# Grouped convolution, context add, linear layer with routed LoRA, bias and residual

A Trainium2 kernel in raw Bass, and a series of changes to it. Each change is traced through the code, then its result is given.

The kernel runs 32 tiles; each is convolved on PE, gets a context row added, and goes through a 2048-wide linear layer in four output chunks plus a LoRA term weighted by a softmax over the active adapters. Operands are scaled by powers of two and split into fp16 high parts, made by ACT except for `zcat`, and low parts, made by DVE; the split weights stay in `W16`, where they overwrite the raw fp32 weights `LAG` slots behind. Convolution uses the PSUM banks `C`, routing uses `Z` and `Z1`, the chunks use `Y`, and DVE adds each chunk and each LoRA product into the residual in `xres`, from which SP stores the result. The first two tiles are interleaved with weight preparation in straight-line code, and later tiles, except the last two, run in a loop of two tiles per trip. Counting semaphores order the engines: `w_hi` and `w_lo` for weights, `y_done` and `y_free` for chunks, `l_done` and `l_free` for LoRA products, `x_hi` and `x_lo` for the input.

## The inputs

The reference program's inputs, by name, type and shape:

~~~text
x: float32 [32, 128, 2048]
cond_128: float32 [32, 128]
fside_S_0: float32 [128]
L0_cond_weight: float32 [128, 32, 9]
L0_cond_c_weight: float32 [128, 128]
L0_ffn_W_base: float32 [2048, 2048]
L0_ffn_b_base: float32 [2048]
L0_ffn_lora_A: float32 [16, 8, 2048]
L0_ffn_lora_B: float32 [16, 2048, 8]
L0_ffn_router_W: float32 [16, 2048]
L0_ffn_router_b: float32 [16]
L0_ffn_domain_prior: float32 [16]
L0_ffn_active: int32 [4]
~~~

## The kernel

This version passes the check below. Parts that the changes do not touch are left out, as marked.

~~~python
from contextlib import ExitStack
import concourse.bass as bass
from concourse import mybir
ALU = mybir.AluOpType
ACT = mybir.ActivationFunctionType
AX = mybir.AxisListType
F32 = mybir.dt.float32
F16 = mybir.dt.float16
BF16 = mybir.dt.bfloat16
I32 = mybir.dt.int32
ABSMAX = bass.bass_isa.ReduceOp.absmax
P = 128
N = 32
L = 2048
O = 2048
G = 4
CG = 32
K = 9
R = 4
M = L // R
TAP = K + R - 1
OC = 512
NOC = O // OC
KB = L // P
MB = M // P
E = 16
EA = 4
RK = 8
ZR = EA * RK
ZC = ZR + EA
SCALING = 16.0 / 8.0
EPS = 1e-12
EXPONENT = 0x7F800000
TOP = 2.0 ** 13
UNTOP = 2.0 ** -14
FLOOR = 2.0 ** -40
LAG = 4
HUGE = 3e38
START_C = 2
START_Y = NOC
SM_STEPS = 14
def adaln_ffn(nc, xc, xr, wconv, ctx_w, bias, cw, wt, loraA, routerW, loraB, b_base, router_bp, active, out):
    ctx_rows = nc.dram_tensor("ctx_rows", (N, P), F32).ap()
    with ExitStack() as ctx:
        def sb(name, shape, dt):
            return ctx.enter_context(nc.sbuf_tensor(name, shape, dt))
        def sem(name):
            return ctx.enter_context(nc.semaphore(name))
        W16 = sb("W16", [P, (NOC * KB + LAG) * 2 * OC], F16)
        W32 = W16[:, :].bitcast(F32)
        xf = sb("xf", [P, G, M], F32)
        xh = sb("xh", [P, 2, G, M + 2], F16)
        hs = sb("hs", [P, 2, OC], F32)
        h16 = sb("h16", [P, 2, 2, KB, P], F16)
        T16 = sb("T16", [P, 2, G, TAP * CG], F16)
        A16 = sb("A16", [P, KB, 2 * ZC], F16)
        B16 = sb("B16", [3 * ZR, O], F16)
        biasb = sb("biasb", [P, O], F32)
        xres = sb("xres", [P, 2, O], F32)
# ... lines 60 to 63 left out
        zT = sb("zT", [P, 2, P], F16)
        sc = sb("sc", [P, 2, 8], F32)
        tmp = sb("tmp", [P, 8], F32)
        yinv = sb("yinv", [P, 2, 8], F32)
        cst = sb("cst", [P, 16], F32)
        cmx = sb("cmx", [P, 16], F32)
        wmx = sb("wmx", [P, NOC, KB], F32)
        junk = sb("junk", [P, 2, OC], BF16)
        wam = sb("wam", [P, NOC, 2], F32)
# ... lines 73 to 103 left out
        Y = [ctx.enter_context(nc.psum_tensor(f"Y{i}", [P, OC], F32)) for i in range(NOC)]
        C = [ctx.enter_context(nc.psum_tensor(f"C{i}", [P, OC], F32)) for i in range(2)]
        Z = ctx.enter_context(nc.psum_tensor("Z", [P, OC], F32))
        Z1 = ctx.enter_context(nc.psum_tensor("Z1", [P, OC], F32))
        Q = Z1[:, :].bitcast(F16)
# ... lines 109 to 171 left out
        z_done = sem("z_done")
        l_undo = sem("l_undo")
        first_undo = sem("first_undo")
        sm_step = sem("sm_step")
        sm_exp = sem("sm_exp")
        z_ready = sem("z_ready")
        z_turned = sem("z_turned")
        zT_ready = sem("zT_ready")
        y_done = sem("y_done")
        l_done = sem("l_done")
        l_free = sem("l_free")
        biased = sem("biased")
        y_free = sem("y_free")
        out_done = sem("out_done")
        block = ctx.enter_context(nc.Block())
        FIRST = [(0, 0), (1, 0), (0, 1), (1, 1), (0, 2), (1, 2), (0, 3), (1, 3)]
        L_FIRST = [C[0], C[1], Z, C[0], C[1], Z, Y[0], Y[1]]
        L_BANK = [C[0], C[1], C[0], Z]
        MAX_QUARTERS = [2, 2, 1, 1]
        B_BANK = [Y[1], Z1, Y[2], Y[3]]
        def wslot(oc, kb, half):
            at = ((oc * KB + kb) * 2 + half) * OC
            return W16[:, at:at + OC]
        def wraw(oc, kb, n=1):
            at = (oc * KB + kb + LAG) * OC
            return W32[:, at:at + n * OC]
        @block.sync
        def _(sp):
            def load_ctx(n):
                row = ctx_rows[n:n + 1, :] if isinstance(n, int) else ctx_rows[bass.ds(n, 1), :]
                sp.dma_start(ctxb[:, :], row.partition_broadcast(P)).then_inc(c_in, 16)
            def load_x(n):
                sp.wait_ge(x_hi, n)
                sp.wait_ge(x_lo, n)
                sp.dma_start(xf[:, :, :], xc[n]).then_inc(x_in, 16)
                load_ctx(n)
            def load_res(n, b):
                sp.dma_start(xres[:, b, :], xr[n]).then_inc(xr_in[b], 16)
            def load_w(oc):
                for q in range(4):
                    sp.dma_start(wraw(oc, 4 * q, 4), wt[oc, :, q * 4 * OC:(q + 1) * 4 * OC]).then_inc(in_W[oc][q], 16)
            sp.dma_start(cw_sb, cw).then_inc(in_cw, 16)
            sp.dma_start(xf[:, :, :], xc[0]).then_inc(x_in, 16)
# ... lines 215 to 224 left out
            sp.dma_start(B_raw, loraB).then_inc(in_B, 16)
            sp.dma_start(biasb[:, :], b_base.partition_broadcast(P)).then_inc(in_b, 16)
            load_w(1)
            load_w(2)
            load_res(0, 0)
            sp.wait_ge(b_picked, NOC)
            sp.wait_ge(b_max, 1)
            load_res(1, 1)
            load_x(2)
# ... lines 234 to 236 left out
            for t in range(2):
                sp.wait_ge(y_free, START_Y + 7 + t)
                sp.wait_ge(l_free, NOC * (t + 1))
                sp.wait_ge(biased, t + 1)
                for oc in range(NOC):
                    sp.dma_start(out[t, :, oc * OC:(oc + 1) * OC], xres[:, t, oc * OC:(oc + 1) * OC]).then_inc(out_done, 16)
                sp.wait_ge(out_done, 64 * (t + 1))
                load_res(t + 2, t)
            load_x(4)
            def store(t, b, oc):
                if oc < NOC - 1:
                    sp.wait_ge(l_free, 4 * t + oc + 1)
                else:
                    sp.wait_ge(y_free, 4 * t + oc + 1 + START_Y)
                sp.dma_start(out[t, :, oc * OC:(oc + 1) * OC], xres[:, b, oc * OC:(oc + 1) * OC]).then_inc(out_done, 16)
            def tile(t, b, more_x, more_res):
                store(t, b, 0)
                store(t, b, 1)
                if more_x:
                    load_x(t + 3)
                store(t, b, 2)
                store(t, b, 3)
                if more_res:
                    sp.wait_ge(out_done, 64 * (t + 1))
                    load_res(t + 2, b)
# ... lines 262 to 269 left out
        def _(pool):
# ... lines 271 to 278 left out
            def all_max(oc):
                pool.wait_ge(w_max, oc + 1)
                nc.gpsimd.partition_all_reduce(wam[:, oc, 1:2], wam[:, oc, 0:1], P, ABSMAX).then_inc(w_allmax, 1)
                pool.wait_ge(w_allmax, oc + 1)
            pool.wait_ge(c_max, 1)
            nc.gpsimd.partition_all_reduce(cmx[:, 8:11], cmx[:, 0:3], P, ABSMAX).then_inc(c_allmax, 1)
            pool.wait_ge(c_allmax, 1)
            pool.wait_ge(x_max, 1)
# ... lines 287 to 292 left out
            pool.wait_ge(a_max, 1)
            nc.gpsimd.partition_all_reduce(cmx[:, 11:13], cmx[:, 3:5], P, ABSMAX).then_inc(a_allmax, 1)
            pool.wait_ge(a_allmax, 1)
            pool.wait_ge(b_max, 1)
            nc.gpsimd.partition_all_reduce(cmx[:, 13:14], cmx[:, 5:6], P, ABSMAX).then_inc(b_allmax, 1)
            pool.wait_ge(b_allmax, 1)
            for oc in range(1, NOC):
# ... lines 300 to 305 left out
        def _(act):
# ... lines 307 to 312 left out
            act.dma_start(ctx_rows, ctxn).then_inc(ctx_stored, 16)
            def split_x(n, b):
                act.wait_ge(x_scale, n + 1)
                nc.scalar.activation(xh[:, 0, :, 1:M + 1], xf[:, :, :], ACT.Copy, scale=sc[:, b, 1:2]).then_inc(x_hi, 1)
            def split_h(n, b, mb):
                act.wait_ge(bank_free, 4 * n + mb + 1 + START_C)
                nc.scalar.activation(h16[:, b, 0, 4 * mb:4 * mb + 4, :].rearrange("p k c -> p (k c)"), hs[:, mb % 2, :],
                                     ACT.Copy, scale=sc[:, b, 2:3]).then_inc(h_hi, 1)
            def split_w(oc, kbs):
                act.wait_ge(w_scale, oc + 1)
                for kb in kbs:
                    if oc * KB + kb >= LAG:
                        act.wait_ge(w_lo, oc * KB + kb - LAG + 1)
                    nc.scalar.activation(wslot(oc, kb, 0), wraw(oc, kb), ACT.Copy, scale=wsc[:, oc, 0:1]).then_inc(w_hi, 1)
            summed = [0]
            def sum_w(oc, qs):
                for q in qs:
                    act.wait_ge(in_W[oc][q], 16)
                    for kb in range(4 * q, 4 * q + 4):
                        summed[0] += 1
                        if summed[0] > 2:
                            act.wait_ge(w_sum, summed[0] - 2)
                        nc.scalar.activation(junk[:, summed[0] % 2, :], wraw(oc, kb), ACT.Abs,
                                             accum_out=wmx[:, oc, kb:kb + 1]).then_inc(w_sum, 1)
            def exp(t):
                act.wait_ge(sm_step, SM_STEPS * t + 4)
                nc.scalar.activation(sm[:, 8:12], sm[:, 0:4], ACT.Exp, bias=sm[:, 4:5], accum_out=sm[:, 12:13]).then_inc(sm_exp, 1)
            def copy_zT(t, b, turned):
                act.wait_ge(z_turned, turned)
                nc.scalar.copy(zT[:, b, :], Q[:, b * P:(b + 1) * P]).then_inc(zT_ready, 1)
            act.wait_ge(c_scale, 1)
            act.wait_ge(in_T, 16 * R)
            nc.scalar.activation(T16[:, 0, :, :], T32, ACT.Copy, scale=cst[:, 0:1]).then_inc(t_hi, 1)
            split_x(0, 0)
            act.wait_ge(prior_ready, 1)
            nc.scalar.activation(rbp[0:E, 2:3], rbp[0:E, 1:2], ACT.Ln).then_inc(log_ready, 1)
            act.wait_ge(ctx_stored, 16)
            split_h(0, 0, 0)
            split_h(0, 0, 1)
            sum_w(0, range(MAX_QUARTERS[0], 4))
            split_h(0, 0, 2)
            split_h(0, 0, 3)
            split_w(0, range(KB))
            split_x(1, 1)
            act.wait_ge(a_picked, 3)
            for i in range(2):
                nc.scalar.copy(AT32[:, i * KB // 2:(i + 1) * KB // 2, :],
                               Y[i + 1][:, 0:KB // 2 * ZC].rearrange("p (k c) -> p k c", c=ZC)).then_inc(a_left, 1)
            sum_w(1, range(MAX_QUARTERS[1], 3))
            act.wait_ge(a_scale, 1)
            nc.scalar.activation(A16[:, :, 0:ZR], AT32[:, :, 0:ZR], ACT.Copy, scale=cst[:, 3:4]).then_inc(a_hi, 1)
            nc.scalar.activation(A16[:, :, ZR:ZC], AT32[:, :, ZR:ZC], ACT.Copy, scale=cst[:, 4:5]).then_inc(a_hi, 1)
            act.wait_ge(t_lo, 1)
            split_h(1, 1, 0)
            split_h(1, 1, 1)
            split_h(1, 1, 2)
            split_h(1, 1, 3)
            act.wait_ge(b_picked, NOC)
            act.wait_ge(b_scale, 1)
            for oc in range(NOC):
                nc.scalar.activation(B16[:, oc * OC:(oc + 1) * OC], B_BANK[oc][0:3 * ZR, :], ACT.Copy,
                                     scale=cst[0:3 * ZR, 5:6]).then_inc(b_hi, 1)
            sum_w(1, [3])
            exp(0)
            split_w(1, range(KB))
            sum_w(2, range(MAX_QUARTERS[2], 3))
            exp(1)
            sum_w(2, [3])
            split_w(2, range(KB))
            sum_w(3, range(MAX_QUARTERS[3], 3))
            copy_zT(0, 0, 2)
            copy_zT(1, 1, 2)
            sum_w(3, [3])
            split_w(3, range(3 * KB // 4))
            split_x(2, 0)
            split_w(3, range(3 * KB // 4, KB))
            for mb in range(MB):
                split_h(2, 0, mb)
            split_x(3, 1)
            def tile(t, b, conv, split):
                exp(t)
                if conv:
                    split_h(t + 1, 1 - b, 0)
                    split_h(t + 1, 1 - b, 1)
                copy_zT(t, b, t + 1)
                if conv:
                    split_h(t + 1, 1 - b, 2)
                    split_h(t + 1, 1 - b, 3)
                if split:
                    split_x(t + 2, b)
            with act.Fori(2, N - 2, 2) as t:
                for b in range(2):
                    tile(t + b, b, True, True)
            tile(N - 2, 0, True, False)
            tile(N - 1, 1, False, False)
        @block.vector
        def _(dve):
            step = [0]
            def link(ins):
                step[0] += 1
                ins.then_inc(dve_link, 1)
                dve.wait_ge(dve_link, step[0])
            nc.vector.memset(cmx[:, :], FLOOR).then_inc(y_free, START_Y)
            nc.vector.memset(tmp[:, :], 0.0).then_inc(bank_free, START_C)
            dve.wait_ge(in_act, 16)
            link(nc.vector.tensor_copy(actf[:, 0, :], acti[:, :]))
            link(nc.vector.tensor_scalar(actf[:, 1, :], actf[:, 0, :], 0.0, float(E), ALU.is_lt, ALU.mult))
            link(nc.vector.tensor_tensor(actf[:, 2, :], actf[:, 0, :], actf[:, 1, :], ALU.add))
            link(nc.vector.tensor_scalar(actf[:, 3, :], actf[:, 2, :], 0.0, float(E - 1), ALU.max, ALU.min))
            dve.wait_ge(iotas, 2)
            link(nc.vector.tensor_scalar(jrow[:, :], actf[:, 3, :], float(RK), None, ALU.mult))
# ... lines 424 to 433 left out
            nc.vector.tensor_scalar(selr[:, :], actf[:, 3, :], pcol[:, 0:1], None, ALU.is_equal).then_inc(sel_ready, 1)
            def max_x(n):
                dve.wait_ge(x_in, 16 * (n + 1))
                nc.vector.tensor_reduce(amx[:, 0:1], xf[:, :, :], AX.XY, ALU.max, apply_absolute_value=True).then_inc(x_max, 1)
            SCALE_STEPS = 5
            def scale_x(n, b):
                def wait(k):
                    dve.wait_ge(scale_step, SCALE_STEPS * n + k)
                if not (isinstance(n, int) and n == 0):
                    dve.wait_ge(h_lo, 4 * n)
                dve.wait_ge(x_allmax, n + 1)
                nc.vector.tensor_scalar(sc[:, b, 0:1], amx[:, 1:2], FLOOR, None, ALU.max).then_inc(scale_step, 1)
                wait(1)
                nc.vector.tensor_scalar(tmp[:, 0:1].bitcast(I32), sc[:, b, 0:1].bitcast(I32), EXPONENT, EXPONENT,
                                        ALU.bitwise_and, ALU.bitwise_xor)
                nc.vector.tensor_scalar(tmp[:, 1:2].bitcast(I32), sc[:, b, 0:1].bitcast(I32), EXPONENT, None, ALU.bitwise_and)
                nc.vector.tensor_scalar(tmp[:, 2:3], sc[:, b, 0:1], cmx[:, 10:11], cmx[:, 9:10], ALU.mult, ALU.add).then_inc(scale_step, 1)
                wait(2)
                nc.vector.tensor_scalar(tmp[:, 3:4].bitcast(I32), tmp[:, 2:3].bitcast(I32), EXPONENT, EXPONENT,
                                        ALU.bitwise_and, ALU.bitwise_xor)
                nc.vector.tensor_scalar(sc[:, b, 4:5].bitcast(I32), tmp[:, 2:3].bitcast(I32), EXPONENT, None, ALU.bitwise_and)
                nc.vector.tensor_scalar(sc[:, b, 1:2], tmp[:, 0:1], TOP, None, ALU.mult)
                nc.vector.tensor_scalar(tmp[:, 4:5], tmp[:, 1:2], UNTOP, cst[:, 8:9], ALU.mult, ALU.mult).then_inc(scale_step, 1)
                wait(3)
                nc.vector.tensor_scalar(sc[:, b, 3:4], tmp[:, 3:4], TOP, None, ALU.mult).then_inc(scale_step, 1)
                nc.vector.tensor_scalar(tmp[:, 5:6], sc[:, b, 1:2], cst[:, 0:1], None, ALU.mult).then_inc(scale_step, 1)
                wait(5)
                nc.vector.tensor_tensor(sc[:, b, 2:3], tmp[:, 4:5], sc[:, b, 3:4], ALU.mult).then_inc(x_scale, 1)
            def split_x(n, b):
                dve.wait_ge(x_hi, n + 1)
                nc.vector.scalar_tensor_tensor(out=xh[:, 1, :, 1:M + 1], in0=xf[:, :, :], scalar=sc[:, b, 1:2],
                                               in1=xh[:, 0, :, 1:M + 1], op0=ALU.mult, op1=ALU.subtract).then_inc(x_lo, 1)
            def scale_ctx(n):
                dve.wait_ge(c_in, 16 * (n + 1))
                nc.vector.tensor_scalar(ctxs[:, :], ctxb[:, :], tmp[:, 5:6], None, ALU.mult).then_inc(ctx_scaled, 1)
            def stage_h(n, mb):
                if mb >= 2 or not (isinstance(n, int) and n == 0):
                    dve.wait_ge(h_lo, 4 * n + mb - 1)
                if mb == 0:
                    dve.wait_ge(ctx_scaled, n + 1)
                dve.wait_ge(conv_done, 4 * n + mb + 1)
                nc.vector.tensor_tensor(hs[:, mb % 2, :].rearrange("p (r g c) -> p r g c", r=R, g=G),
                                        C[mb % 2][:, :].rearrange("p (g r c) -> p r g c", r=R, g=G),
                                        ctxs[:, :].rearrange("p (o g c) -> p o g c", o=1, g=G).to_broadcast([P, R, G, CG]),
                                        ALU.add).then_inc(bank_free, 1)
            def split_h(n, b, mb):
                dve.wait_ge(h_hi, 4 * n + mb + 1)
                nc.vector.scalar_tensor_tensor(out=h16[:, b, 1, 4 * mb:4 * mb + 4, :].rearrange("p k c -> p (k c)"), in0=hs[:, mb % 2, :],
                                               scalar=sc[:, b, 2:3], in1=h16[:, b, 0, 4 * mb:4 * mb + 4, :].rearrange("p k c -> p (k c)"),
                                               op0=ALU.mult, op1=ALU.subtract).then_inc(h_lo, 1)
            def conv_half(n, b, half):
                for mb in (2 * half, 2 * half + 1):
                    stage_h(n, mb)
                for mb in (2 * half, 2 * half + 1):
                    split_h(n, b, mb)
            def make_scales(lo, hi):
                link(nc.vector.tensor_scalar(cmx[:, 8 + lo:8 + hi], cmx[:, 8 + lo:8 + hi], FLOOR, None, ALU.max))
                nc.vector.tensor_scalar(cst[:, lo:hi].bitcast(I32), cmx[:, 8 + lo:8 + hi].bitcast(I32), EXPONENT, EXPONENT,
                                        ALU.bitwise_and, ALU.bitwise_xor)
                link(nc.vector.tensor_scalar(cst[:, 8 + lo:8 + hi].bitcast(I32), cmx[:, 8 + lo:8 + hi].bitcast(I32), EXPONENT, None,
                                             ALU.bitwise_and))
                nc.vector.tensor_scalar(cst[:, 8 + lo:8 + hi], cst[:, 8 + lo:8 + hi], UNTOP, None, ALU.mult)
                return nc.vector.tensor_scalar(cst[:, lo:hi], cst[:, lo:hi], TOP, None, ALU.mult)
            def max_w(oc, qs):
                for q in qs:
                    dve.wait_ge(in_W[oc][q], 16)
                    nc.vector.tensor_reduce(wmx[:, oc, 4 * q:4 * q + 4], wraw(oc, 4 * q, 4).rearrange("p (k o) -> p k o", k=4), AX.X,
                                            ALU.max, apply_absolute_value=True).then_inc(w_qmax, 1)
            def scale_w(oc):
                maxed = sum(MAX_QUARTERS[0:oc + 1])
                dve.wait_ge(w_qmax, maxed)
                dve.wait_ge(w_sum, KB // 4 * (4 * (oc + 1) - maxed))
                nc.vector.tensor_reduce(wam[:, oc, 0:1], wmx[:, oc, :], AX.X, ALU.max).then_inc(w_max, 1)
                dve.wait_ge(w_allmax, oc + 1)
                link(nc.vector.tensor_scalar(wam[:, oc, 1:2], wam[:, oc, 1:2], FLOOR, None, ALU.max))
                nc.vector.tensor_scalar(wsc[:, oc, 0:1].bitcast(I32), wam[:, oc, 1:2].bitcast(I32), EXPONENT, EXPONENT,
                                        ALU.bitwise_and, ALU.bitwise_xor)
                link(nc.vector.tensor_scalar(wsc[:, oc, 1:2].bitcast(I32), wam[:, oc, 1:2].bitcast(I32), EXPONENT, None,
                                             ALU.bitwise_and))
                nc.vector.tensor_scalar(wsc[:, oc, 1:2], wsc[:, oc, 1:2], UNTOP, UNTOP, ALU.mult, ALU.mult)
                nc.vector.tensor_scalar(wsc[:, oc, 0:1], wsc[:, oc, 0:1], TOP, None, ALU.mult).then_inc(w_scale, 1)
            def low_w(oc, kbs):
                dve.wait_ge(w_scale, oc + 1)
                for kb in kbs:
                    dve.wait_ge(w_hi, oc * KB + kb + 1)
                    nc.vector.scalar_tensor_tensor(out=wslot(oc, kb, 1), in0=wraw(oc, kb), scalar=wsc[:, oc, 0:1],
                                                   in1=wslot(oc, kb, 0), op0=ALU.mult, op1=ALU.subtract).then_inc(w_lo, 1)
# ... lines 521 to 524 left out
            dve.wait_ge(ctx_left, 1)
            nc.vector.tensor_reduce(cmx[0:N, 1:2], ctxn, AX.X, ALU.max, apply_absolute_value=True).then_inc(c_max, 1)
            dve.wait_ge(c_allmax, 1)
            make_scales(0, 3).then_inc(c_scale, 1)
            dve.wait_ge(c_scale, 1)
            scale_x(0, 0)
            dve.wait_ge(in_rb, 16)
            nc.vector.tensor_scalar(rbp[0:E, 1:2], rbp[0:E, 1:2], EPS, None, ALU.add).then_inc(prior_ready, 1)
            dve.wait_ge(t_hi, 1)
            nc.vector.scalar_tensor_tensor(out=T16[:, 1, :, :], in0=T32, scalar=cst[:, 0:1],
                                           in1=T16[:, 0, :, :], op0=ALU.mult, op1=ALU.subtract).then_inc(t_lo, 1)
            scale_ctx(0)
            split_x(0, 0)
            dve.wait_ge(log_ready, 1)
            link(nc.vector.tensor_tensor(rbp[0:E, 3:4], rbp[0:E, 2:3], rbp[0:E, 0:1], ALU.add))
            link(nc.vector.memset(rpbc, 0.0))
            nc.vector.tensor_scalar(rpbc, rpbc, rbp[0:E, 3:4], None, ALU.add).then_inc(rpb_ready, 1)
            max_w(0, range(MAX_QUARTERS[0]))
            conv_half(0, 0, 0)
            stage_h(0, 2)
            stage_h(0, 3)
            scale_w(0)
            split_h(0, 0, 2)
            split_h(0, 0, 3)
            low_w(0, range(KB // 2))
            max_x(1)
            low_w(0, range(KB // 2, 3 * KB // 4))
            scale_x(1, 1)
            scale_ctx(1)
            low_w(0, range(3 * KB // 4, KB))
            split_x(1, 1)
            dve.wait_ge(a_left, 2)
            nc.vector.tensor_reduce(cmx[:, 3:4], AT32[:, :, 0:ZR], AX.XY, ALU.max, apply_absolute_value=True)
            nc.vector.tensor_reduce(cmx[:, 4:5], AT32[:, :, ZR:ZC], AX.XY, ALU.max, apply_absolute_value=True).then_inc(a_max, 1)
            dve.wait_ge(in_B, 16)
            link(nc.vector.tensor_reduce(picks[:, 1:2], B_raw, AX.X, ALU.max, apply_absolute_value=True))
            nc.vector.tensor_scalar(cmx[:, 5:6], picks[:, 1:2], HUGE, picks[:, 0:1], ALU.min, ALU.mult).then_inc(b_max, 1)
            dve.wait_ge(a_allmax, 1)
            make_scales(3, 5).then_inc(a_scale, 1)
            stage_h(1, 0)
            stage_h(1, 1)
            dve.wait_ge(b_allmax, 1)
            make_scales(5, 6).then_inc(b_scale, 1)
            dve.wait_ge(bias4_made, 1)
            nc.vector.tensor_copy(bias4[:, :], Z[:, 0:EA]).then_inc(bias4_left, 1)
            split_h(1, 1, 0)
            stage_h(1, 2)
            split_h(1, 1, 1)
            dve.wait_ge(a_hi, 2)
            nc.vector.scalar_tensor_tensor(out=A16[:, :, ZC:ZC + ZR], in0=AT32[:, :, 0:ZR], scalar=cst[:, 3:4],
                                           in1=A16[:, :, 0:ZR], op0=ALU.mult, op1=ALU.subtract).then_inc(a_lo, 1)
            nc.vector.scalar_tensor_tensor(out=A16[:, :, ZC + ZR:2 * ZC], in0=AT32[:, :, ZR:ZC], scalar=cst[:, 4:5],
                                           in1=A16[:, :, ZR:ZC], op0=ALU.mult, op1=ALU.subtract).then_inc(a_lo, 1)
            stage_h(1, 3)
            split_h(1, 1, 2)
            split_h(1, 1, 3)
            for oc in range(NOC):
                o = slice(oc * OC, (oc + 1) * OC)
                dve.wait_ge(b_hi, oc + 1)
                nc.vector.scalar_tensor_tensor(out=B16[ZR:2 * ZR, o], in0=B_BANK[oc][ZR:2 * ZR, :], scalar=cst[ZR:2 * ZR, 5:6],
                                               in1=B16[ZR:2 * ZR, o], op0=ALU.mult, op1=ALU.subtract).then_inc(b_lo, 1)
            max_w(1, range(MAX_QUARTERS[1]))
            scale_w(1)
            def softmax(t, b, bank=Z):
                def wait(k):
                    dve.wait_ge(sm_step, SM_STEPS * t + k)
                if not (isinstance(t, int) and t == 0):
                    dve.wait_ge(z_ready, t)
                dve.wait_ge(z_done, t + 1)
                nc.vector.tensor_scalar(yinv[:, b, 4:5], sc[:, b, 4:5], cst[:, 12:13], UNTOP, ALU.mult, ALU.mult)
                zb = bank[:, 0:2 * ZC]
                nc.vector.tensor_copy(zs[:, ZC:2 * ZC], zb[:, ZC:2 * ZC]).then_inc(sm_step, 1)
                wait(1)
                nc.vector.tensor_tensor(zs[:, 0:ZC], zb[:, 0:ZC], zs[:, ZC:2 * ZC], ALU.add).then_inc(sm_step, 1)
                wait(2)
                nc.vector.scalar_tensor_tensor(out=sm[:, 0:4], in0=zs[:, ZR:ZC], scalar=yinv[:, b, 4:5], in1=bias4[:, :],
                                               op0=ALU.mult, op1=ALU.add).then_inc(sm_step, 1)
                wait(3)
                nc.vector.tensor_reduce(sm[:, 4:5], sm[:, 0:4], AX.X, ALU.max, negate=True).then_inc(sm_step, 1)
                dve.wait_ge(sm_exp, t + 1)
                nc.vector.reciprocal(sm[:, 13:14], sm[:, 12:13]).then_inc(sm_step, 1)
                wait(5)
                nc.vector.tensor_scalar(sm[:, 16:20], sm[:, 8:12], sm[:, 13:14], cst[:, 11:12], ALU.mult, ALU.mult).then_inc(sm_step, 1)
                wait(6)
                nc.vector.tensor_tensor(zr[:, :].rearrange("p (j r) -> p j r", j=EA), zs[:, 0:ZR].rearrange("p (j r) -> p j r", j=EA),
                                        sm[:, 16:20].rearrange("p (j o) -> p j o", o=1).to_broadcast([P, EA, RK]), ALU.mult).then_inc(sm_step, 1)
                wait(7)
                nc.vector.tensor_reduce(sm[:, 20:21], zr[:, :], AX.X, ALU.max, apply_absolute_value=True).then_inc(sm_step, 1)
                wait(8)
                nc.vector.tensor_scalar(sm[:, 21:22], sm[:, 20:21], FLOOR, None, ALU.max).then_inc(sm_step, 1)
                wait(9)
                nc.vector.tensor_scalar(sm[:, 22:23].bitcast(I32), sm[:, 21:22].bitcast(I32), EXPONENT, EXPONENT,
                                        ALU.bitwise_and, ALU.bitwise_xor).then_inc(sm_step, 1)
                nc.vector.tensor_scalar(sm[:, 23:24].bitcast(I32), sm[:, 21:22].bitcast(I32), EXPONENT, None, ALU.bitwise_and).then_inc(sm_step, 1)
                wait(10)
                nc.vector.tensor_scalar(sm[:, 24:25], sm[:, 22:23], TOP, None, ALU.mult).then_inc(sm_step, 1)
                wait(11)
                nc.vector.tensor_scalar(sm[:, 25:26], sm[:, 23:24], UNTOP, cst[:, 13:14], ALU.mult, ALU.mult).then_inc(sm_step, 1)
                wait(12)
                nc.vector.tensor_scalar(zcat[:, b, 0:2 * ZR].rearrange("p (n c) -> p n c", n=2),
                                        zr[:, :].rearrange("p (o c) -> p o c", o=1).to_broadcast([P, 2, ZR]), sm[:, 24:25], None,
                                        ALU.mult).then_inc(sm_step, 1)
                wait(14)
                nc.vector.tensor_scalar(yinv[:, b, 5:6], sm[:, 25:26], sc[:, b, 4:5], UNTOP * SCALING, ALU.mult, ALU.mult).then_inc(l_undo, 1)
                nc.vector.scalar_tensor_tensor(out=zcat[:, b, 2 * ZR:3 * ZR], in0=zr[:, :], scalar=sm[:, 24:25],
                                               in1=zcat[:, b, 0:ZR], op0=ALU.mult, op1=ALU.subtract).then_inc(z_ready, 1)
            def leave(t, b, oc, bank, done):
                dve.wait_ge(y_done, done)
                nc.vector.scalar_tensor_tensor(out=xres[:, b, oc * OC:(oc + 1) * OC], in0=bank[:, :], scalar=yinv[:, b, oc:oc + 1],
                                               in1=xres[:, b, oc * OC:(oc + 1) * OC], op0=ALU.mult, op1=ALU.add).then_inc(y_free, 1)
            def add_lora(t, b, oc, bank):
                dve.wait_ge(l_done, 4 * t + oc + 1)
                nc.vector.scalar_tensor_tensor(out=xres[:, b, oc * OC:(oc + 1) * OC], in0=bank[:, :], scalar=yinv[:, b, 5:6],
                                               in1=xres[:, b, oc * OC:(oc + 1) * OC], op0=ALU.mult, op1=ALU.add).then_inc(l_free, 1)
            def add_bias(b):
                nc.vector.tensor_tensor(xres[:, b, :], xres[:, b, :], biasb[:, :], ALU.add).then_inc(biased, 1)
            def first_undo_scales(oc):
                dve.wait_ge(w_scale, oc + 1)
                for t in range(2):
                    nc.vector.tensor_scalar(yinv[:, t, oc:oc + 1], wsc[:, oc, 1:2], sc[:, t, 4:5], None, ALU.mult).then_inc(first_undo, 1)
            def leave_first(i):
                t, oc = FIRST[i]
                dve.wait_ge(first_undo, 2 * (oc + 1))
                leave(t, t, oc, Y[i % NOC], i + 1)
            def add_lora_first(k):
                add_lora(k // NOC, k // NOC, k % NOC, L_FIRST[k])
            dve.wait_ge(padded, 4)
            softmax(0, 0)
            low_w(1, range(KB))
            max_w(2, range(MAX_QUARTERS[2]))
            softmax(1, 1, Z1)
            scale_w(2)
            for oc in range(3):
                first_undo_scales(oc)
            dve.wait_ge(xr_in[0], 16)
            dve.wait_ge(xr_in[1], 16)
            leave_first(0)
            leave_first(1)
            low_w(2, range(KB))
            leave_first(2)
            max_w(3, range(MAX_QUARTERS[3]))
            leave_first(3)
            max_x(2)
            scale_w(3)
            first_undo_scales(3)
            dve.wait_ge(first_undo, 2 * NOC)
            scale_x(2, 0)
            scale_ctx(2)
            low_w(3, range(KB // 3))
            leave_first(4)
            dve.wait_ge(y_free, START_Y + 3)
            add_lora_first(0)
            add_lora_first(1)
            dve.wait_ge(y_free, START_Y + 5)
            add_lora_first(2)
            low_w(3, range(KB // 3, KB))
            split_x(2, 0)
            leave_first(5)
            for k in (3, 4, 5):
                add_lora_first(k)
            dve.wait_ge(l_free, 4)
            leave_first(6)
            dve.wait_ge(y_free, START_Y + 6)
            add_lora_first(6)
            add_lora_first(7)
            conv_half(2, 0, 0)
            conv_half(2, 0, 1)
            dve.wait_ge(in_b, 16)
            dve.wait_ge(y_free, START_Y + 7)
            add_bias(0)
            max_x(3)
            scale_x(3, 1)
            scale_ctx(3)
            dve.wait_ge(l_free, 8)
            leave_first(7)
            split_x(3, 1)
            dve.wait_ge(y_free, START_Y + 8)
            add_bias(1)
            def tile(t, b, conv, split):
                dve.wait_ge(l_free, 4 * t)
                nc.vector.tensor_scalar(yinv[:, b, 0:4], wsc[:, :, 1], sc[:, b, 4:5], None, ALU.mult)
                softmax(t, b)
                if conv:
                    conv_half(t + 1, 1 - b, 0)
                if split:
                    max_x(t + 2)
                dve.wait_ge(xr_in[b], 8 * (t - b) + 16)
                add_bias(b)
                dve.wait_ge(biased, t + 1)
                leave(t, b, 0, Y[0], 4 * t + 1)
                if conv:
                    conv_half(t + 1, 1 - b, 1)
                leave(t, b, 1, Y[1], 4 * t + 2)
                dve.wait_ge(y_free, 4 * t + 1 + START_Y)
                add_lora(t, b, 0, L_BANK[0])
                if split:
                    scale_x(t + 2, b)
                    scale_ctx(t + 2)
                    split_x(t + 2, b)
                leave(t, b, 2, Y[2], 4 * t + 3)
                dve.wait_ge(y_free, 4 * t + 3 + START_Y)
                for oc in range(1, NOC):
                    add_lora(t, b, oc, L_BANK[oc])
                dve.wait_ge(l_free, 4 * t + 4)
                leave(t, b, 3, Y[3], 4 * t + 4)
            with dve.Fori(2, N - 2, 2) as t:
                for b in range(2):
                    tile(t + b, b, True, True)
            tile(N - 2, 0, True, False)
            tile(N - 1, 1, False, False)
        @block.tensor
        def _(pe):
            def conv(n, mb, free):
                pe.wait_ge(bank_free, free)
                for g in range(G):
                    o = C[mb % 2][:, g * P:(g + 1) * P]
                    for a in range(3):
                        for xp, wp in ((0, 0), (0, 1), (1, 0)):
                            mm = nc.tensor.matmul(o, xh[:, xp, g, mb * P + 2 - a:mb * P + 2 - a + P],
                                                  T16[:, wp, g, a * P:(a + 1) * P],
                                                  start=(a == 0 and xp == 0 and wp == 0), stop=(a == 2 and xp == 1))
                mm.then_inc(conv_done, 1)
            def z_products(b, kb, zbank):
                zb = zbank[:, 0:2 * ZC]
                nc.tensor.matmul(zb, h16[:, b, 0, kb, :], A16[:, kb, :], start=kb == 0, stop=False)
                return nc.tensor.matmul(zb[:, 0:ZC], h16[:, b, 1, kb, :], A16[:, kb, 0:ZC], start=False, stop=kb == KB - 1)
# ... lines 751 to 763 left out
            def turn(b, ready):
                pe.wait_ge(z_ready, ready)
                nc.tensor.transpose(Q[:, b * P:(b + 1) * P], zcat[:, b, :], ident[:, :]).then_inc(z_turned, 1)
            def lora(b, oc, bank):
                nc.tensor.matmul(bank[:, :], zT[0:3 * ZR, b, :], B16[:, oc * OC:(oc + 1) * OC], start=True, stop=True).then_inc(l_done, 1)
            pe.wait_ge(in_ctx, 32)
            pe.wait_ge(padded, 1)
# ... lines 771 to 774 left out
            def picked(kb):
                return Y[1 + kb // 8][:, (kb % 8) * ZC:(kb % 8 + 1) * ZC]
            def pick_a(kbs):
                for kb in kbs:
                    mm = nc.tensor.matmul(picked(kb)[:, 0:ZR], A_raw[:, kb * P:(kb + 1) * P], sel[:, 0:ZR], start=True, stop=True)
                mm.then_inc(a_picked, 1)
# ... lines 781 to 794 left out
            def first(i, fresh=False):
                t, oc = FIRST[i]
                if i >= NOC:
                    pe.wait_ge(y_free, i + 1)
                products(t, oc, Y[i % NOC], fresh=fresh, zbank=Z1 if i == 1 else None)
            pe.wait_ge(h_lo, 4)
# ... lines 801 to 816 left out
            first(1)
            pe.wait_ge(b_lo, NOC)
            first(2, fresh=True)
            first(3)
# ... lines 821 to 824 left out
            def lora_first(k):
                if k >= 3:
                    pe.wait_ge(l_free, k - 2)
                lora(k // NOC, k % NOC, L_FIRST[k])
            for k in (0, 1, 2):
# ... lines 830 to 833 left out
            first(6, fresh=True)
            pe.wait_ge(y_free, START_Y + 6)
            for k in (6, 7):
                lora_first(k)
            pe.wait_ge(x_lo, 3)
            pe.wait_ge(l_free, 5)
            for mb in range(MB):
                conv(2, mb, 2 * MB + mb + 1)
            first(7)
            def tile(t, b, more):
                def chunk(oc):
                    pe.wait_ge(y_free, 4 * t + oc + 1)
                    products(b, oc, Y[oc], zbank=Z if oc == 0 else None)
                pe.wait_ge(h_lo, 4 * (t + 1))
                pe.wait_ge(l_free, 4 * t)
                chunk(0)
                if more:
                    pe.wait_ge(x_lo, t + 2)
                    conv(t + 1, 0, 4 * (t + 1) + 1)
                    conv(t + 1, 1, 4 * (t + 1) + 2)
                chunk(1)
                turn(b, t + 1)
                if more:
                    conv(t + 1, 2, 4 * (t + 1) + 3)
                    conv(t + 1, 3, 4 * (t + 1) + 4)
                pe.wait_ge(zT_ready, t + 1)
                if more:
                    pe.wait_ge(bank_free, START_C + 4 * (t + 1) + 3)
                lora(b, 0, L_BANK[0])
                chunk(2)
                if more:
                    pe.wait_ge(bank_free, START_C + 4 * (t + 1) + 4)
                lora(b, 1, L_BANK[1])
                pe.wait_ge(l_free, 4 * t + 1)
                lora(b, 2, L_BANK[2])
                lora(b, 3, L_BANK[3])
                chunk(3)
# ... lines 871 to 875 left out
_OUT = (N, P, L)
def kernel(**inputs):
# ... lines 878 to 898 left out
    args = [nc.dram_tensor(k, v.shape, mybir.dt.from_np(v.dtype), kind="ExternalInput").ap() for k, v in arrays.items()]
    args.append(nc.dram_tensor("out", _OUT, F32, kind="ExternalOutput").ap())
# ... lines 901 to 903 left out
~~~

## The check

Each version is built for the chip and then run in the instruction-level simulator with its race detector on. The run must end, and the outputs must be finite and agree with the reference within bounds. A version can fail by a data race (a PSUM bank conflict among them), a semaphore race, a deadlock, NaN or inf, wrong values, a read of memory that it has not written, or a refusal by the build. The simulator fills memory that was never written with NaN and refuses most reads of bytes that still belong to an earlier tile.

## Change 1, to the kernel above

~~~diff
--- before.py
+++ after.py
@@ -187,7 +187,7 @@
         FIRST = [(0, 0), (1, 0), (0, 1), (1, 1), (0, 2), (1, 2), (0, 3), (1, 3)]
         L_FIRST = [C[0], C[1], Z, C[0], C[1], Z, Y[0], Y[1]]
         L_BANK = [C[0], C[1], C[0], Z]
-        MAX_QUARTERS = [2, 2, 1, 1]
+        MAX_QUARTERS = [2, 1, 2, 1]
         B_BANK = [Y[1], Z1, Y[2], Y[3]]
         def wslot(oc, kb, half):
             at = ((oc * KB + kb) * 2 + half) * OC
@@ -695,10 +695,12 @@
             max_x(3)
             scale_x(3, 1)
             scale_ctx(3)
+            split_x(3, 1)
+            add_lora_first(6)
+            leave_first(7)
+            dve.wait_ge(y_free, START_Y + 8)
+            add_lora_first(7)
             dve.wait_ge(l_free, 8)
-            leave_first(7)
-            split_x(3, 1)
-            dve.wait_ge(y_free, START_Y + 8)
             add_bias(1)
             def tile(t, b, conv, split):
                 dve.wait_ge(l_free, 4 * t)
~~~

The change sets MAX_QUARTERS to [2, 1, 2, 1] and, ahead of add_bias(1), places split_x(3, 1), add_lora_first(6), leave_first(7) and add_lora_first(7) with y_free and l_free waits. Two things are to be checked: whether max_w and sum_w together match the counts scale_w waits for, and whether every L_FIRST product enters xres, and is counted in l_free, exactly once.

DVE maxes 2, 1, 2 and 1 quarters and ACT sums the other 2, 3, 2 and 3. `scale_w` asks `w_qmax` for 2, 3, 5, 6 and `w_sum` for 8, 20, 28, 40, which are exactly the running totals. The first place holds.

Outside the hunk, `add_lora_first(6)` and `add_lora_first(7)` still follow `dve.wait_ge(y_free, START_Y + 6)`, ahead of `conv_half(2, 0, 0)`. The added lines call both again. The first pair already brings `l_free` to 8, and `conv_half(2, 0, 1)` brings `h_lo` to 12. PE's tile 2 asks for `h_lo` 12, `l_free` 8 and, in `chunk(0)`, `y_free` 9, reached at `leave_first(4)`. So PE may write `Y[0]` once `conv_half(2, 0, 1)` is done.

The repeated `add_lora_first(6)` reads `L_FIRST[6]`, which is `Y[0]`, and waits only for `l_done` 7, true since its first run. Nothing orders that read against PE's writes: a data race, and on one PSUM bank a collision the chip does not arbitrate. The doubled LoRA terms in `xres` and the two extra counts in `l_free` are further faults.

Verdict: it fails with a data race.

Result: the version failed with a data race.

~~~text
PsumBankConflict: PSUM bank conflict (core 0): DVE READ(Y0) and the earlier PE WRITE(Y0) both use PSUM bank 0, partitions 0-31, and nothing orders them: the earlier instruction is PE instruction #950 and engine DVE is only synchronized with PE instructions through #881. Two engines may not access one 2048-byte PSUM bank within the same 32-partition quadrant at the same time, reads included and whether or not their bytes overlap (here partitions 0-127 on PE and 0-127 on DVE): the bank is one single-ported RAM per partition and the hardware does not arbitrate. On trn2 the NEFF runs to completion and NRT reports TRAINIUM_NC_ERROR_TYPE_PSUM_COLLISION (NRT_EXEC_COMPLETED_WITH_ERR, code 1004), a colliding read can return corrupted data and a colliding Activation or DVE write is mostly dropped; measured for every pairing of a PE write, an Activation read or write and a DVE read or write in one block, clean across quadrants and across banks. Order the two with a semaphore wait, or put them on different banks. (neuron-cc's scheduler fences such pairs, in a pass concourse does not run; Tile serializes the accesses to each PSUM bank.)
[cut]
~~~

## Change 2, to the kernel above

~~~diff
--- before.py
+++ after.py
@@ -187,7 +187,7 @@
         FIRST = [(0, 0), (1, 0), (0, 1), (1, 1), (0, 2), (1, 2), (0, 3), (1, 3)]
         L_FIRST = [C[0], C[1], Z, C[0], C[1], Z, Y[0], Y[1]]
         L_BANK = [C[0], C[1], C[0], Z]
-        MAX_QUARTERS = [2, 2, 1, 1]
+        MAX_QUARTERS = [2, 1, 2, 1]
         B_BANK = [Y[1], Z1, Y[2], Y[3]]
         def wslot(oc, kb, half):
             at = ((oc * KB + kb) * 2 + half) * OC
~~~

The change sets MAX_QUARTERS to [2, 1, 2, 1], so ACT sums one more quarter of the second weight chunk and DVE maxes one more of the third. Two things are to be checked: whether max_w and sum_w together fill all of wmx for each chunk, and whether the w_qmax and w_sum counts in scale_w are reached without a wait cycle between ACT and DVE.

`max_w` writes four columns of `wmx` for each quarter in `range(MAX_QUARTERS[oc])`, and `sum_w` writes one column per `kb`. Chunk 1 gets quarter 0 from DVE, 1 and 2 from `sum_w(1, range(MAX_QUARTERS[1], 3))`, and 3 from `sum_w(1, [3])`. Chunk 2 gets 0 and 1 from DVE, 2 and 3 from ACT. Chunks 0 and 3 divide 2 to 2 and 1 to 3. Every column has one writer, and a sum of absolute values is never below their maximum.

`scale_w` asks `w_qmax` for 2, 3, 5, 6 and `w_sum` for 8, 20, 28, 40. ACT's quarters add up to 2, 5, 7, 10, four increments each, so the totals agree. The 20th sum stands ahead of `split_w(1, range(KB))`, which needs `w_scale` 2. The 28th stands behind that split and `exp(1)`; these need `low_w(1, range(KB))` and `softmax(1, 1, Z1)`, both ahead of `scale_w(2)` on DVE. The 40th follows `copy_zT(1, 1, 2)`, fed by that softmax's `z_ready`. No sum depends on the `scale_w` that waits for it, so no cycle forms.

Verdict: it passes the check.

Result: the version passed the check.

## Change 3, on top of change 2

~~~diff
--- before.py
+++ after.py
@@ -187,7 +187,7 @@
         FIRST = [(0, 0), (1, 0), (0, 1), (1, 1), (0, 2), (1, 2), (0, 3), (1, 3)]
         L_FIRST = [C[0], C[1], Z, C[0], C[1], Z, Y[0], Y[1]]
         L_BANK = [C[0], C[1], C[0], Z]
-        MAX_QUARTERS = [2, 1, 2, 1]
+        MAX_QUARTERS = [2, 1, 1, 2]
         B_BANK = [Y[1], Z1, Y[2], Y[3]]
         def wslot(oc, kb, half):
             at = ((oc * KB + kb) * 2 + half) * OC
@@ -706,8 +706,6 @@
                 softmax(t, b)
                 if conv:
                     conv_half(t + 1, 1 - b, 0)
-                if split:
-                    max_x(t + 2)
                 dve.wait_ge(xr_in[b], 8 * (t - b) + 16)
                 add_bias(b)
                 dve.wait_ge(biased, t + 1)
@@ -718,6 +716,7 @@
                 dve.wait_ge(y_free, 4 * t + 1 + START_Y)
                 add_lora(t, b, 0, L_BANK[0])
                 if split:
+                    max_x(t + 2)
                     scale_x(t + 2, b)
                     scale_ctx(t + 2)
                     split_x(t + 2, b)
~~~

The change sets MAX_QUARTERS to [2, 1, 1, 2] and moves max_x(t + 2) in the DVE tile from after conv_half to just before scale_x. Two things are to be checked: whether scale_w's w_qmax and w_sum thresholds match the quarters max_w and sum_w now handle, and whether the later x_max still lets x_allmax, x_lo and load_x advance without a wait cycle.

Chunk 2 is maxed in quarter 0 and summed in 1 to 3. Chunk 3 is maxed in 0 and 1 and summed in 2 by `sum_w(3, range(MAX_QUARTERS[3], 3))` and in 3 by `sum_w(3, [3])`. DVE's running quarters are 2, 3, 4, 6 and ACT's are 2, 5, 8, 10, giving `w_sum` 8, 20, 32, 40. `scale_w` asks for those same numbers, and each chunk's sums precede its `split_w` on ACT.

`max_x(t + 2)` needs the input of tile t + 2. SP's `load_x(t + 2)` waits for `x_hi` and `x_lo` at t + 2, supplied before DVE enters tile t. The DVE steps that now precede `max_x` wait for `xr_in[b]`, `conv_done`, `h_hi`, `y_done` and `l_done`. PE's `conv(t + 1, ...)` needs `x_lo` t + 2 and `bank_free` counts from `stage_h` calls ahead of `max_x`, and ACT issues its `split_h(t + 1, ...)` calls ahead of `split_x(t + 2, b)`. None of them needs `x_max` t + 3.

`scale_x(t + 2, b)` still follows with its wait for `x_allmax`. `load_x(t + 3)` overwrites `xf` only after `x_lo` t + 3, which DVE raises after `max_x` has read it. No cycle and no early overwrite exists.

Verdict: it passes the check.

Result: the version passed the check.
